# A change to a kernel

A Trainium2 kernel in raw Bass. Each change is traced through the code before it is run; then its result is given, and at the end why.

## The inputs

The reference program's inputs, by name, type and shape:

~~~text
L0_attn_hidden_states: float32 [2, 2048, 256]
L0_attn_Wq: float32 [256, 256]
L0_attn_bq: float32 [256]
L0_attn_Wk: float32 [256, 256]
L0_attn_bk: float32 [256]
L0_attn_Wv: float32 [256, 256]
L0_attn_bv: float32 [256]
L0_ffn_W_r: float32 [256, 256]
L0_ffn_W_k: float32 [256, 256]
L0_ffn_W_v: float32 [256, 256]
L0_ffn_mu_r: float32 [256]
L0_ffn_mu_k: float32 [256]
~~~

## The kernel

This version passes the check below. Parts that the changes do not touch are left out, as marked.

~~~python
import itertools
from contextlib import ExitStack
import numpy as np
import concourse.bass as bass
from concourse import mybir
F32 = mybir.dt.float32
BF16 = mybir.dt.bfloat16
ALU = mybir.AluOpType
ACT = mybir.ActivationFunctionType
AX = mybir.AxisListType
BATCH, SEQ, DIM = 2, 2048, 256
HEADS, HEAD_DIM = 16, 16
PAIRS = HEAD_DIM // 2
P = 128
CHUNKS = DIM // P
TOK = 512
HALF = SEQ // 2
BLOCKS = SEQ // TOK
TILES = SEQ // P
TPB = TOK // P
ALL_HEADS = BATCH * HEADS
LAST = ALL_HEADS - 1
A_GROUPS = BATCH * BLOCKS
PARTS = 3
BAND_GROUPS = [(a, PARTS - a) for a in range(PARTS)]
LOADS = 2 * PARTS
ROWS = sum(reps for _, reps in BAND_GROUPS) * HEAD_DIM
ROWS_M = ROWS + PARTS
VCOLS = 32
SCALE = float(HEAD_DIM) ** -0.5
EPS = 1e-5
DMA = 16
QUAD = 4
QUADS = ALL_HEADS // QUAD
QUAD_ROWS = QUAD * HEAD_DIM
QUAD_STEPS = 6
STACKS = 4
STAGES = 8
UNITS = TILES * BLOCKS
SCORE_BANKS = 3
PV_CREDIT = 2
RING_CREDIT = 2
MAX_UNITS = 2 * TILES
LEAD = 3
EARLY = 2 * LEAD
NEG_CYCLE = TILES - LEAD + 1
CTX_BUFS = 2
R_AHEAD = 2
FLIPS = 4 * 4
POOL_BLOCKS = 2
RECIP_CYCLE = 4
STAT_HEAD, STAT_CYCLE = HEADS + 1, 8
FLIP_HEAD, FLIP_CYCLES = HEADS + 8, (6, 10)
MIXED_BUFS = 3
GATE_BUFS = 3
POOL_OUT = BLOCKS
END = A_GROUPS - 1
LATE = TPB - 2
def projections():
    for b in range(BATCH):
        first = b * QUADS // BATCH
        yield from (("qk", first, n) for n in range(BLOCKS))
        if b == 0:
            yield from (("v", b, n) for n in range(TILES // 2))
        yield from (("qk", g, n) for g in range(first + 1, first + QUADS // BATCH) for n in range(BLOCKS))
        if b > 0:
            yield from (("v", b, n) for n in range(TILES // 2))
WORK = list(projections())
EARLY_V = BLOCKS + TILES // 2
BEFORE_MAXIMA = EARLY_V + 1
FIRST_ORDER = [0, 1, BLOCKS, 2, 3]
PLACE = {n: place for place, n in enumerate([*FIRST_ORDER, *range(len(FIRST_ORDER), len(WORK))])}
STORED = {(g, n): s for s, (g, n) in enumerate((g, n) for kind, g, n in WORK if kind == "qk" and g > 0)}
def period_ops(h):
    for kt in range(TILES):
        ops = []
        for u in (2 * kt + EARLY, 2 * kt + EARLY + 1):
            if u < MAX_UNITS:
                if h + 1 <= LAST:
                    ops.append(("max", h + 1, u))
                    if u == MAX_UNITS - 1:
                        ops.append(("cut", h + 1, 0))
            elif h + 2 <= LAST:
                ops.append(("max", h + 2, u - MAX_UNITS))
        if 0 < h < LAST and kt == 0:
            ops.insert(1, ("turn", h - 1, 0))
        if 0 < h < LAST and kt == RECIP_CYCLE:
            ops.append(("recip", h - 1, 0))
        if kt == STAT_CYCLE and 0 <= h - STAT_HEAD < POOL_BLOCKS * TPB:
            ops.append(("stat", h - STAT_HEAD, 0))
        flip = (h - FLIP_HEAD) * len(FLIP_CYCLES)
        if kt in FLIP_CYCLES and 0 <= flip < POOL_BLOCKS * TPB:
            ops.append(("flip", flip + FLIP_CYCLES.index(kt), 0))
        yield ops
OPENING = [("max", 0, u) for u in range(MAX_UNITS)] + [("cut", 0, 0)]
OPENING += [("max", 1, 0), ("max", 1, 1), ("neg", 0, 0)] + [("max", 1, u) for u in range(2, EARLY)]
HELD_BACK = (("max", 0, MAX_UNITS - 1), ("max", 1, 1), ("max", 1, 2), ("max", 1, 3), ("max", 1, 4))
def ring_len(ops):
    return sum(kind in ("max", "neg") for kind, _, _ in ops)
RING_BASE = [ring_len(OPENING)]
FIRST_NEG_READ = ring_len(OPENING[:OPENING.index(("neg", 0, 0)) + 1])
for _h in range(ALL_HEADS):
    RING_BASE.append(RING_BASE[_h] + sum(ring_len(_ops) for _ops in period_ops(_h)))
RING_TOTAL = RING_BASE[ALL_HEADS]
def neg_place(h):
    return NEG_CYCLE, BLOCKS - 1 if h < LAST else 0
def item(h, kt, j):
    return h * UNITS + kt * BLOCKS + j + h + (h < LAST and (kt, j) >= neg_place(h + 1))
def neg_item(h):
    return item(h - 1, *neg_place(h)) - 1
def stacked(h):
    return DMA * LOADS * (h // STACKS + 1 + (h % STACKS == 0))
def build(nc, x_tok, x_ch, w_qk, b_qk, w_v, b_v, w_rkv, mu, cos_t, sin_t, ident, ident_h, out):
    raw_d = nc.dram_tensor("qk_raw", (QUADS, P, SEQ), F32, kind="Internal").ap()
    with ExitStack() as ctx:
        def sb(name, shape, dt=F32):
            return ctx.enter_context(nc.sbuf_tensor(name, shape, dt))
        def pb(name, shape):
            return ctx.enter_context(nc.psum_tensor(name, shape, F32))
        def sem(name):
            return ctx.enter_context(nc.semaphore(name))
        v_all = sb("v_all", [P, ALL_HEADS, TILES, HEAD_DIM])
        xz = sb("xz", [P, BATCH * TILES * DIM])
        q_stack = sb("q_stack", [P, STACKS, SEQ], BF16)
        k_stack = sb("k_stack", [P, STACKS, SEQ], BF16)
# ... lines 126 to 130 left out
        id16 = sb("id16", [P, P], BF16)
        w_qk_s = sb("w_qk_s", [P, CHUNKS, QUADS // BATCH * P])
        w_v_s = sb("w_v_s", [P, CHUNKS, DIM])
        b_qk_s = sb("b_qk_s", [P, QUADS // BATCH + 1])
        b_v_s = sb("b_v_s", [P, DIM])
        w_rkv_s = sb("w_rkv_s", [P, 3, CHUNKS, DIM])
# ... lines 137 to 145 left out
        eps_s = sb("eps_s", [P, TILES])
        minus_half = sb("minus_half", [P, TILES])
        recip = sb("recip", [P, CTX_BUFS, TILES])
        stats = sb("stats", [P, BATCH * TILES, 6])
        moments = sb("moments", [P, BATCH * TILES, 2])
        rstd = sb("rstd", [P, BATCH * TILES])
        rstd2 = sb("rstd2", [P, BATCH * TILES])
        shift = sb("shift", [P, (A_GROUPS - POOL_OUT) * TPB])
        x_s = xz[:, :].rearrange("p (b c t) -> p b c t", b=BATCH, c=CHUNKS)
        z_all = xz[:, :].rearrange("p (t b d) -> p t b d", b=BATCH, d=DIM)
        stage = probs[:, :, :, :].rearrange("p g j t -> p (g j) t")
        cuts = rope[:, 0:3 * SEQ].bitcast(BF16).rearrange("p (b a t) -> p b a t", b=2, a=PARTS)
# ... lines 158 to 162 left out
        def cut(words):
            a = rope[:, taken[0]:taken[0] + words]
            taken[0] += words
            return a
# ... lines 167 to 196 left out
        w_first_in = sem("w_first_in")
        b_first_in = sem("b_first_in")
        x_first_in = sem("x_first_in")
        w_qk_in = sem("w_qk_in")
        w_v_in = sem("w_v_in")
        b_v_in = sem("b_v_in")
        tables_in = [sem(f"tables_in{i}") for i in range(BLOCKS)]
# ... lines 204 to 228 left out
        neg_ready = sem("neg_ready")
        neg_step = sem("neg_step")
        neg_cut = sem("neg_cut")
        recip_ready = sem("recip_ready")
        ctx_ready = sem("ctx_ready")
        x_tok_in = sem("x_tok_in")
        z_ready = sem("z_ready")
        c_in = sem("c_in")
        c_small = sem("c_small")
        stat_step = sem("stat_step")
        moments_ready = sem("moments_ready")
        eps_added = sem("eps_added")
        rstd_ready = sem("rstd_ready")
        rstd2_ready = sem("rstd2_ready")
        y_pool_ready = sem("y_pool_ready")
        flip_ready = sem("flip_ready")
        y_landed = [sem(f"y_landed{n}") for n in range(BLOCKS)]
        y_late_ready = sem("y_late_ready")
        y_ready = sem("y_ready")
        y_turned = sem("y_turned")
        y_ch_ready = sem("y_ch_ready")
        edge_ready = sem("edge_ready")
        prev_ready = sem("prev_ready")
        mixed_ready = sem("mixed_ready")
        r_ready = sem("r_ready")
# ... lines 254 to 267 left out
        def after(eng, signal, count):
            if count > 0:
                eng.wait_ge(signal, count)
        def half_of(i):
            return slice(i * HALF, (i + 1) * HALF)
        def block_of(n):
            return slice(n * TOK, (n + 1) * TOK)
        def z_tile(tile):
            return z_all[:, tile % TILES, tile // TILES, :]
        def z_block(n):
            t = n % BLOCKS * TPB
            return z_all[:, t:t + TPB, n // BLOCKS, :]
        @block.sync
        def _(sp):
            def load_x(n):
                b, t = n // BLOCKS, n % BLOCKS * TOK
                sp.dma_start(x_s[:, b, :, t:t + TOK], x_ch[:, :, n * TOK:(n + 1) * TOK].rearrange("c p t -> p c t"))\
                    .then_inc(x_in[n], DMA)
            def load_part(h, part, t):
# ... lines 287 to 290 left out
                for a, reps in BAND_GROUPS:
                    rows = slice(first * HEAD_DIM, (first + reps) * HEAD_DIM)
                    first += reps
                    if a == part:
                        sp.dma_start(q_stack[rows, buf, t], q[:, a:a + 1, :].broadcast_to([HEAD_DIM, reps, t.stop - t.start]))\
# ... lines 296 to 300 left out
            def load_stacks(h):
                for part in range(PARTS):
                    yield from load_part(h, part, slice(0, SEQ))
            def store_raw(n):
                _, g, t = WORK[n]
                s = STORED[g, t]
                sp.wait_ge(evacuated, n - BLOCKS + 1)
                sp.dma_start(raw_d[g, :, t * TOK:(t + 1) * TOK], stage[:, s % STAGES, :])\
                    .then_inc(stage_out[s % STAGES], DMA)
            def load_raw(g):
                for n in range(BLOCKS):
                    s = STORED[g, n]
                    sp.wait_ge(stage_out[s % STAGES], (s // STAGES + 1) * DMA)
                if g == 1:
                    sp.wait_ge(low_ready, BLOCKS)
                else:
                    sp.wait_ge(quad_ready, g - 1)
                sp.dma_start(raw, raw_d[g, :, :]).then_inc(raw_in, DMA)
                for e in range(2):
                    sp.dma_start(swapped[e::2, :], raw_d[g, 1 - e::2, :]).then_inc(raw_in, DMA)
            def load_neg(h):
                if h == 0:
                    sp.wait_ge(ring_freed, RING_CREDIT + FIRST_NEG_READ)
                else:
                    sp.wait_ge(exps_done, SCORE_BANKS + neg_item(h) + 1)
                sp.dma_start(q_stack[ROWS:ROWS_M, h % STACKS, :], neg_rows[0:PARTS * TILES, :])\
                    .then_inc(neg_in[h % STACKS], DMA)
            for c, signal in enumerate((x_first_in, x_in[0])):
                sp.dma_start(x_s[:, 0, c, 0:TOK], x_ch[c, :, 0:TOK]).then_inc(signal, DMA)
            def load_tables(n):
                t = block_of(n)
                sp.dma_start(cos_s[:, t], cos_t[:, t]).then_inc(tables_in[n], DMA)
                sp.dma_start(sin_s[:, t], sin_t[:, t]).then_inc(tables_in[n], DMA)
            load_tables(0)
            load_x(1)
            sp.dma_start(w_v_s[:, :, :], w_v.rearrange("(c p) n -> p c n", p=P)).then_inc(w_v_in, DMA)
            load_tables(1)
            for n in range(2, BLOCKS):
                load_x(n)
                load_tables(n)
            for dst, src, signal in (
                    (w_qk_s[:, :, P:], w_qk.rearrange("(c p) m -> p c m", p=P)[:, :, P:], w_qk_in),
                    (b_v_s[:, :], b_v.partition_broadcast(P), b_v_in),
                    (id32[:, :], ident, ident_in), (id16[:, :], ident_h, ident_in)):
                sp.dma_start(dst, src).then_inc(signal, DMA)
            for i in range(2):
                for part, signal in enumerate((high_ready, mid_ready, low_ready)):
                    sp.wait_ge(signal, 2 * (i + 1))
                    for _ in load_part(0, part, half_of(i)):
                        pass
            for n in range(BLOCKS, A_GROUPS):
                load_x(n)
            others = (x for h in range(1, QUAD) for x in load_stacks(h))
            for n, (kind, g, t) in enumerate(WORK):
                if kind == "qk" and g > 0:
                    store_raw(n)
                    for _ in range(2):
                        next(others, None)
                    if (g, t) == (1, BLOCKS - 1):
                        load_raw(1)
            load_neg(0)
            sp.wait_ge(evacuated, len(WORK) - BLOCKS)
            for b in range(BATCH):
                sp.dma_start(z_all[:, :, b, :], x_tok[b * SEQ:(b + 1) * SEQ, :].rearrange("(t p) d -> p t d", p=P))\
                    .then_inc(x_tok_in, DMA)
            sp.dma_start(w_rkv_s[:, :, :, :], w_rkv.rearrange("w (c p) n -> p w c n", p=P)).then_inc(c_in, DMA)
            sp.dma_start(mu_s[:, :, :], mu).then_inc(c_in, DMA)
            def land(n):
                sp.wait_ge(flip_ready, (n + 1) * TPB)
                after(sp, edge_ready, n if n > 1 else 0)
                src = flipped_y[:, n % 2, :].rearrange("p (m b t) -> p b m t", m=CHUNKS * TPB, t=VCOLS)
                dst = y_ch[:, n % 2].rearrange("p c (q a t) -> p a (c q) t", q=TPB, t=VCOLS)
                for a in range(P // VCOLS):
                    for b in range(P // VCOLS):
                        sp.dma_start(dst[b * VCOLS:(b + 1) * VCOLS, a], src[a * VCOLS:(a + 1) * VCOLS, b])\
                            .then_inc(y_landed[n], DMA)
            for h in range(LAST):
                load_neg(h + 1)
                if h % QUAD == 0 and 2 + h // QUAD < QUADS:
                    load_raw(2 + h // QUAD)
                if h + STACKS < ALL_HEADS:
# ... lines 382 to 398 left out
            for q in range(LATE, TPB):
                sp.wait_ge(last_ready, q - LATE + 1)
                sp.dma_start(out_t[:, END * TPB + q, :], z_block(END)[:, q]).then_inc(out_done, DMA)
            sp.wait_ge(out_done, DMA * (END + 1 + TPB - LATE))
        @block.tensor
        def _(pe):
            pe.sem_inc(pv_done, PV_CREDIT)
            def project(n):
# ... lines 407 to 412 left out
                if kind == "qk":
                    b, t = a * BATCH // QUADS, i * TOK
                    m = a % (QUADS // BATCH) * P
                    if n == 0:
                        pe.wait_ge(w_first_in, DMA)
                        pe.wait_ge(x_first_in, DMA)
                    else:
                        pe.wait_ge(x_in[b * BLOCKS + i], DMA)
                    if (a, i) == (1, 0):
                        pe.wait_ge(w_qk_in, DMA)
                    for c in range(CHUNKS):
                        if n == 0 and c > 0:
# ... lines 425 to 428 left out
                else:
                    if (a, i) == (0, 0):
                        pe.wait_ge(w_v_in, DMA)
                    pe.wait_ge(x_in[a * BLOCKS + i // 2], DMA)
                    for k in range(2):
# ... lines 434 to 453 left out
            def negatives(h, bank):
                pe.wait_ge(neg_cut, h + 1)
                rows = neg_cuts[:, :, :].rearrange("p a t -> p (a t)")
                for g in range(0, PARTS * TILES, VCOLS):
                    top = min(g + VCOLS, PARTS * TILES)
                    mm = pe.matmul(bank[g:top, 0:P], rows[:, g:top], id16[:, :], start=True, stop=True)
                return mm
            def ring_ops(ops, k):
                for kind, h, unit in ops:
                    if kind == "max":
                        yield from maximum(k, h, unit)
                        k += 1
                    elif kind == "neg":
                        pe.wait_ge(ring_freed, k + 1)
                        negatives(h, ring_ps[k % 2]).then_inc(ring_filled, 1)
                        k += 1
                        yield
            def pv(h, kt):
                for j in range(BLOCKS):
                    pe.wait_ge(exps_done, SCORE_BANKS + item(h, kt, j) + 1)
                    mm = pe.matmul(pv_ps[j * VCOLS:(j + 1) * VCOLS, :], v_aug[:, h % 2, kt, :],
                                   probs[:, kt % 2, j, :], start=kt == 0, stop=kt == TILES - 1,
                                   skip_group_check=True)
                mm.then_inc(pv_done, 1)
            def turn(n):
                pe.wait_ge(y_ready, n - BLOCKS + 1)
                if n == BLOCKS:
                    pe.wait_ge(gate_ready, R_AHEAD)
                after(pe, y_ch_ready, n - BLOCKS)
                for c in range(CHUNKS):
                    for q in range(TPB):
                        mm = pe.transpose(turn_ps[:, c * TOK + q * P:c * TOK + (q + 1) * P],
                                          y_blk[n][:, q, c * P:(c + 1) * P], id32[:, :])
                mm.then_inc(y_turned, 1)
# ... lines 488 to 502 left out
            def period(h):
# ... lines 504 to 534 left out
                if h == LAST:
                    for _ in first_r:
                        pass
            def pv_before(h, kt):
                if kt > 0:
                    if kt == 1:
                        if h == 0:
                            pe.wait_ge(evacuated, len(WORK) - BLOCKS)
                        pe.wait_ge(v_aug_ready, h + 1)
                        after(pe, pv_turned, h)
                    pv(h, kt - 1)
                elif h > 0:
                    pv(h - 1, TILES - 1)
# ... lines 548 to 581 left out
            def project_key(n):
                pe.wait_ge(mixed_ready, n + 1)
                if n == END - 1:
                    pe.wait_ge(y_ch_ready, BLOCKS)
                elif n == END:
                    pe.wait_ge(relu_ready, CHUNKS * (n - 1))
                else:
# ... lines 589 to 594 left out
            def last_value():
                pe.wait_ge(key_ready, END + 1)
                for q in range(TPB):
                    if q % (TPB - 1) == 0:
                        pe.wait_ge(gated_ready, 2 * END - 1 + (q > 0))
                    for c in range(CHUNKS):
                        mm = pe.matmul(last_value_ps[q][:, 0:DIM], key_act[:, END % 2, c, q * P:(q + 1) * P],
                                       w_rkv_s[:, 2, c, :], start=c == 0, stop=c == CHUNKS - 1)
                    mm.then_inc(kv_ready, 1)
            project_key(0)
            for n in range(END - 2):
                if BLOCKS <= n + R_AHEAD + 1 < A_GROUPS:
                    turn(n + R_AHEAD + 1)
                for _ in project_r(n + R_AHEAD, P):
                    pass
                value(n)
                project_key(n + 1)
            for n in (END - 2, END - 1):
                project_key(n + 1)
                value(n)
            for _ in project_r(END, P):
                pass
            last_value()
        @block.scalar
        def _(act):
            act.dma_start(w_qk_s[:, :, 0:P], w_qk.rearrange("(c p) m -> p c m", p=P)[:, :, 0:P]).then_inc(w_first_in, DMA)
            act.dma_start(b_qk_s[:, :], b_qk).then_inc(b_first_in, DMA)
            act.wait_ge(b_first_in, DMA)
            def take(n):
                kind, a, i = WORK[n]
                bank = banks[n]
                act.wait_ge(projected, PLACE[n] + 1)
                if kind == "v":
                    dst = v_all[:, a * HEADS:(a + 1) * HEADS, 2 * i:2 * i + 2, :].rearrange("p h t d -> p t h d")
                    ins = act.copy(dst, bank.rearrange("p (t h d) -> p t h d", t=2, d=HEAD_DIM))
                else:
                    q = a % (QUADS // BATCH)
                    s = STORED[a, i]
                    after(act, stage_out[s % STAGES], s // STAGES * DMA)
                    dst = stage[:, s % STAGES, :]
                    ins = act.activation(dst, bank, ACT.Identity, bias=b_qk_s[:, q:q + 1])
                ins.then_inc(evacuated, 1)
            def cut_high(n):
                t = block_of(n)
                act.wait_ge(rot_ready, n + 1)
                act.activation(cuts[:, 0, 0, t], raw[:, t], ACT.Copy).then_inc(high_ready, 1)
            def cut_mid(n):
                t = block_of(n)
                act.wait_ge(rest_ready, n + 1)
                act.activation(cuts[:, 0, 1, t], raw[:, t], ACT.Copy).then_inc(mid_ready, 1)
# ... lines 645 to 662 left out
            def period(h):
                for kt in range(TILES):
                    act.wait_ge(pv_done, h * TILES + kt + 1)
                    for j in range(BLOCKS):
                        if h < LAST and (kt, j) == neg_place(h + 1):
                            copy_neg(h + 1)
                        n = item(h, kt, j)
                        act.wait_ge(scores_ready, n + 1)
                        act.activation(probs[:, kt % 2, j, :], score_ps[n % SCORE_BANKS][:, :], ACT.Exp,
                                       scale=SCALE).then_inc(exps_done, 1)
            def copy_neg(h):
                n = neg_item(h)
                act.wait_ge(scores_ready, n + 1)
                act.wait_ge(neg_in[(h - 1) % STACKS], ((h - 1) // STACKS + 1) * DMA)
                act.copy(neg_rows[0:PARTS * TILES, :], score_ps[n % SCORE_BANKS][0:PARTS * TILES, 0:P])\
                    .then_inc(exps_done, 1)
            for h in range(ALL_HEADS):
                period(h)
            def take_turned(n):
                act.wait_ge(y_turned, n - BLOCKS + 1)
                act.wait_ge(edge_ready, n)
                for c in range(CHUNKS):
                    ins = act.copy(y_ch[:, n % 2, c, :], turn_ps[:, c * TOK:(c + 1) * TOK])
                ins.then_inc(y_ch_ready, 1)
                act.wait_ge(y_ch_ready, n - BLOCKS + 1)
                act.wait_ge(mixed_ready, n)
                for w in range(2):
                    for c in range(CHUNKS):
                        ins = act.mul(prev_part[:, w, c, 1:], y_ch[:, n % 2, c, 0:TOK - 1], mu_c[:, w, c:c + 1])
                ins.then_inc(prev_ready, 1)
            def sigmoid(n):
                act.wait_ge(r_ready, n + 1)
                after(act, gated_ready, 2 * (n - GATE_BUFS + 1))
                act.activation(gate[:, n % GATE_BUFS].rearrange("p t d -> p (t d)"), r_ps[n][:, :], ACT.Sigmoid)\
                    .then_inc(gate_ready, 1)
            def last_sigmoid(half):
                t = slice(2 * half, 2 * half + 2)
                act.wait_ge(r_ready, END + half + 1)
                act.activation(gate[:, END % GATE_BUFS, t].rearrange("p t d -> p (t d)"),
                               r_ps[END][:, half * TOK:(half + 1) * TOK], ACT.Sigmoid).then_inc(gate_ready, 1)
            def take_key(n):
                act.wait_ge(k_ready, n + 1)
                after(act, key_ready, n)
                for c, o in enumerate(key_ps[n]):
                    act.activation(relu[:, c, :], o, ACT.Relu).then_inc(relu_ready, 1)
                after(act, kv_ready, 2 * (n - 1))
                for c in range(CHUNKS):
                    act.wait_ge(relu_ready, CHUNKS * n + c + 1)
                    ins = act.activation(key_act[:, n % 2, c, :], relu[:, c, :], ACT.Square)
                ins.then_inc(key_ready, 1)
            def finish_tiles(n, count):
                act.wait_ge(shift_ready, n - POOL_OUT + 1)
                first, column = n * TPB, (n - POOL_OUT) * TPB
                for q in range(count):
                    act.activation(z_tile(first + q), z_tile(first + q), ACT.Identity,
                                   bias=shift[:, column + q:column + q + 1],
                                   scale=rstd2[:, first + q:first + q + 1]).then_inc(act_out, 1)
            act.wait_ge(c_small, 1)
            act.wait_ge(ones_set, 2)
            for landed in y_landed:
                act.wait_ge(landed, FLIPS * DMA)
            for n in range(R_AHEAD):
                sigmoid(n)
            take_key(0)
            for n in range(A_GROUPS - 1):
                if BLOCKS <= n + R_AHEAD + 1 < A_GROUPS:
                    take_turned(n + R_AHEAD + 1)
                if n + R_AHEAD < END:
                    sigmoid(n + R_AHEAD)
                take_key(n + 1)
                if n > POOL_OUT:
                    finish_tiles(n - 1, TPB)
            for half in range(2):
                last_sigmoid(half)
            finish_tiles(END - 1, TPB)
            finish_tiles(END, LATE)
            act.wait_ge(act_out, (END - POOL_OUT) * TPB + LATE)
            act.dma_start(out.rearrange("(t p) d -> p t d", p=P)[:, END * TPB:END * TPB + LATE, :], z_block(END)[:, 0:LATE])\
                .then_inc(out_done, DMA)
        @block.gpsimd
        def _(pool):
            pool.memset(k_stack[ROWS:ROWS_M, :, :], 1.0).then_inc(ones_set, 1)
            pool.wait_ge(ones_set, 1)
            pool.memset(zeros[:, :], 0.0)
            pool.memset(eps_s[:, :], EPS)
            pool.memset(minus_half[:, :], -0.5)
            pool.memset(v_aug[:, :, :, HEAD_DIM + 1:VCOLS], 0.0)
            pool.memset(v_aug[:, :, :, HEAD_DIM:HEAD_DIM + 1], 1.0).then_inc(ones_set, 1)
            pool.wait_ge(ones_set, 2)
            def lay_v(h):
                if h > 1:
                    pool.wait_ge(pv_done, PV_CREDIT + (h - 1) * TILES)
                d = h % HEADS * HEAD_DIM
                pool.tensor_tensor(v_aug[:, h % 2, :, 0:HEAD_DIM], v_all[:, h],
                                   b_v_s[:, d:d + HEAD_DIM].unsqueeze(1).broadcast_to([P, TILES, HEAD_DIM]), ALU.add)\
                    .then_inc(v_aug_ready, 1)
            def cut_maxima(h):
                pool.wait_ge(neg_ready, h + 1)
                pool.tensor_tensor(neg_cuts[:, 0, :], neg_max[:, :], zeros[:, :], ALU.add).then_inc(neg_step, 1)
                pool.wait_ge(neg_step, h * 3 + 1)
                pool.tensor_tensor(neg_rest[:, :], neg_max[:, :], neg_cuts[:, 0, :], ALU.subtract).then_inc(neg_step, 1)
                pool.wait_ge(neg_step, h * 3 + 2)
                pool.tensor_tensor(neg_cuts[:, 1, :], neg_rest[:, :], zeros[:, :], ALU.add).then_inc(neg_step, 1)
                pool.wait_ge(neg_step, h * 3 + 3)
                pool.tensor_tensor(neg_cuts[:, 2, :], neg_rest[:, :], neg_cuts[:, 1, :], ALU.subtract)\
                    .then_inc(neg_cut, 1)
            def add_context(h):
                pool.wait_ge(recip_ready, h + 1)
                after(pool, z_ready, h)
                pool.tensor_tensor(ctx_part[:, :, :], ctx_turn[:, h % CTX_BUFS, :, 0:HEAD_DIM],
                                   recip[:, h % CTX_BUFS].unsqueeze(2).broadcast_to([P, TILES, HEAD_DIM]), ALU.mult)\
                    .then_inc(ctx_ready, 1)
                pool.wait_ge(ctx_ready, h + 1)
                z = z_heads[:, :, h, :]
                pool.tensor_tensor(z, z, ctx_part[:, :, :], ALU.add).then_inc(z_ready, 1)
            def turn_quad(g):
                pool.wait_ge(raw_in, 3 * g * DMA)
                pool.tensor_tensor(raw, raw, cos_s, ALU.mult).then_inc(quad_step, 1)
                pool.tensor_tensor(swapped, swapped, sin_s, ALU.mult).then_inc(quad_step, 1)
            def cut_quad_high(g):
                base = (g - 1) * QUAD_STEPS
                pool.wait_ge(quad_step, base + 2)
                pool.tensor_tensor(raw, raw, swapped, ALU.add).then_inc(quad_step, 1)
                if g > 1:
                    for b in range(STACKS):
                        pool.wait_ge(stack_in[b], stacked((g - 2) * QUAD + b))
                pool.wait_ge(quad_step, base + 3)
                pool.tensor_copy(cuts[:, g % 2, 0, :], raw).then_inc(quad_step, 1)
            def cut_quad_mid(g):
                base = (g - 1) * QUAD_STEPS
                pool.wait_ge(quad_step, base + 4)
                pool.tensor_tensor(raw, raw, cuts[:, g % 2, 0, :], ALU.subtract).then_inc(quad_step, 1)
                pool.wait_ge(quad_step, base + 5)
                pool.tensor_copy(cuts[:, g % 2, 1, :], raw).then_inc(quad_step, 1)
            def cut_quad_low(g):
                pool.wait_ge(quad_step, g * QUAD_STEPS)
                pool.tensor_tensor(cuts[:, g % 2, 2, :], raw, cuts[:, g % 2, 1, :], ALU.subtract).then_inc(quad_ready, 1)
            eps_count = [0]
            def inverse(dst, lo, hi, count, signal):
                pool.wait_ge(moments_ready, count)
                pool.tensor_tensor(dst[:, lo:hi], moments[:, lo:hi, 1], eps_s[:, 0:hi - lo], ALU.add).then_inc(eps_added, 1)
                eps_count[0] += 1
                pool.wait_ge(eps_added, eps_count[0])
                pool.tensor_tensor(dst[:, lo:hi], dst[:, lo:hi], minus_half[:, 0:hi - lo], ALU.pow).then_inc(signal, 1)
            def normalise(n):
                pool.wait_ge(rstd_ready, n + 1)
                for q in range(TPB):
                    tile = n * TPB + q
                    ins = pool.tensor_scalar(y_blk[n][:, q, :], z_tile(tile), moments[:, tile, 0:1],
                                             rstd[:, tile:tile + 1], ALU.subtract, ALU.mult)
                ins.then_inc(y_pool_ready, 1)
# ... lines 814 to 824 left out
            pool.wait_ge(evacuated, len(WORK) - BLOCKS)
            pool.wait_ge(x_tok_in, BATCH * DMA)
            z_heads = z_all.rearrange("p t b (h d) -> p t (b h) d", d=HEAD_DIM)
            cut_maxima(1)
            for h in range(ALL_HEADS - 2):
# ... lines 830 to 840 left out
                add_context(h)
                for n in range(POOL_BLOCKS):
                    if h == STAT_HEAD + (n + 1) * TPB - 1:
                        inverse(rstd, n * TPB, (n + 1) * TPB, (n + 1) * TPB, rstd_ready)
                        normalise(n)
                if h + 2 < LAST:
                    cut_maxima(h + 2)
            add_context(LAST - 1)
            for n in range(POOL_BLOCKS, BLOCKS):
                inverse(rstd, n * TPB, (n + 1) * TPB, (n + 1) * TPB, rstd_ready)
            add_context(LAST)
            for n in range(BLOCKS, A_GROUPS):
                inverse(rstd, n * TPB, (n + 1) * TPB, (n + 1) * TPB, rstd_ready)
            def invert_out(lo, hi):
                inverse(rstd2, lo, hi, BATCH * TILES + hi, rstd2_ready)
            for n in range(POOL_OUT):
                invert_out(n * TPB, (n + 1) * TPB)
                pool.wait_ge(rstd2_ready, n + 1)
                for tile in range(n * TPB, (n + 1) * TPB):
                    ins = pool.tensor_scalar(z_tile(tile), z_tile(tile), moments[:, tile, 0:1],
                                             rstd2[:, tile:tile + 1], ALU.subtract, ALU.mult)
                ins.then_inc(out_ready, 1)
            for n in range(POOL_OUT, END):
                invert_out(n * TPB, (n + 1) * TPB)
            for q in range(TPB - 1):
                pool.wait_ge(gated_ready, 2 * END + q + 1)
                pool.tensor_tensor(z_tile(END * TPB + q), gated[:, q], y_blk[END][:, q], ALU.add).then_inc(last_added, 1)
            for lo, hi in ((0, LATE), (LATE, 3), (3, 4)):
                invert_out(END * TPB + lo, END * TPB + hi)
        @block.vector
        def _(dve):
            def turn_block(n):
                t, bank = block_of(n), banks[n]
                dve.wait_ge(projected, PLACE[n] + 1)
                dve.stream_shuffle(swapped[:, t], bank, [lane ^ 1 for lane in range(32)]).then_inc(swap_ready, 1)
                if n == 0:
                    dve.wait_ge(b_first_in, DMA)
                dve.wait_ge(tables_in[n], 2 * DMA)
                dve.scalar_tensor_tensor(raw[:, t], bank, b_qk_s[:, 0:1], cos_s[:, t], ALU.add, ALU.mult)\
                    .then_inc(quad0_taken, 1)
                dve.wait_ge(swap_ready, n + 1)
                dve.scalar_tensor_tensor(swapped[:, t], swapped[:, t], b_qk_s[:, QUADS // BATCH:], sin_s[:, t],
                                         ALU.add, ALU.mult).then_inc(products, 1)
                dve.wait_ge(quad0_taken, n + 1)
                dve.wait_ge(products, n + 1)
                dve.tensor_tensor(raw[:, t], raw[:, t], swapped[:, t], ALU.add).then_inc(rot_ready, 1)
            def cut_rest(n):
                t = block_of(n)
                dve.wait_ge(high_ready, n + 1)
                dve.tensor_tensor(raw[:, t], raw[:, t], cuts[:, 0, 0, t], ALU.subtract).then_inc(rest_ready, 1)
            def cut_low(n):
                t = block_of(n)
                dve.wait_ge(mid_ready, n + 1)
                dve.tensor_tensor(cuts[:, 0, 2, t], raw[:, t], cuts[:, 0, 1, t], ALU.subtract).then_inc(low_ready, 1)
# ... lines 895 to 907 left out
            def ring_reads(ops, k):
                for kind, h, unit in ops:
                    if kind == "cut":
                        dve.wait_ge(ring_freed, RING_CREDIT + k)
                        dve.tensor_reduce(neg_max[:, :], tile_max[:, h % 2], AX.X, ALU.max, negate=True)\
                            .then_inc(neg_ready, 1)
                        if h == LAST:
                            cut_last()
                    elif kind == "turn":
                        turn_context(h)
                    elif kind == "recip":
                        invert_sums(h)
                    elif kind == "stat":
                        dve.wait_ge(z_ready, HEADS)
                        tile_stats([h])
                    elif kind == "flip":
                        if h % TPB == 0:
                            dve.wait_ge(y_pool_ready, h // TPB + 1)
                            dve.wait_ge(quad_ready, QUADS - 1)
                        flip(h // TPB, h % TPB)
                    else:
                        slot = ring_ps[k % 2]
                        dve.wait_ge(ring_filled, k + 1)
                        k += 1
                        if kind == "max":
                            if unit == 0:
                                after(dve, neg_ready, h - 1)
# ... lines 935 to 939 left out
            def cut_last():
                dve.wait_ge(neg_ready, LAST + 1)
                dve.wait_ge(neg_cut, LAST)
                dve.tensor_tensor(neg_cuts[:, 0, :], neg_max[:, :], zeros[:, :], ALU.add).then_inc(neg_step, 1)
                dve.wait_ge(neg_step, LAST * 3 + 1)
                dve.tensor_tensor(neg_rest[:, :], neg_max[:, :], neg_cuts[:, 0, :], ALU.subtract).then_inc(neg_step, 1)
                dve.wait_ge(neg_step, LAST * 3 + 2)
                dve.tensor_tensor(neg_cuts[:, 1, :], neg_rest[:, :], zeros[:, :], ALU.add).then_inc(neg_step, 1)
                dve.wait_ge(neg_step, LAST * 3 + 3)
                dve.tensor_tensor(neg_cuts[:, 2, :], neg_rest[:, :], neg_cuts[:, 1, :], ALU.subtract)\
                    .then_inc(neg_cut, 1)
            def turn_context(h):
                dve.wait_ge(pv_done, PV_CREDIT + (h + 1) * TILES)
                after(dve, ctx_ready, h - CTX_BUFS + 1)
                dve.transpose(ctx_turn[:, h % CTX_BUFS].rearrange("p c v -> p (c v)"), pv_ps[:, :]).then_inc(pv_turned, 1)
            def invert_sums(h):
                dve.wait_ge(pv_turned, h + 1)
                dve.reciprocal(recip[:, h % CTX_BUFS], ctx_turn[:, h % CTX_BUFS, :, HEAD_DIM]).then_inc(recip_ready, 1)
            stat_count = [0]
            def tile_stats(tiles):
                base = stat_count[0]
                stat_count[0] += len(tiles)
                for n, tile in enumerate([*tiles, None]):
                    if tile is not None:
                        dve.bn_stats(stats[:, tile, :], z_tile(tile)).then_inc(stat_step, 1)
                    if n:
                        dve.wait_ge(stat_step, base + n)
                        dve.bn_aggr(moments[:, tiles[n - 1], :], stats[:, tiles[n - 1], :]).then_inc(moments_ready, 1)
            def normalise(n):
                dve.wait_ge(rstd_ready, n + 1)
                for q in range(TPB):
                    tile = n * TPB + q
                    ins = dve.tensor_scalar(y_blk[n][:, q, :], z_tile(tile), moments[:, tile, 0:1],
                                            rstd[:, tile:tile + 1], ALU.subtract, ALU.mult)
                ins.then_inc(y_ready if n >= BLOCKS else y_late_ready, 1)
            def flip(n, q):
                turned = flipped_y[:, n % 2, :].rearrange("p (c q d) -> p q c d", c=CHUNKS, q=TPB)
                dve.transpose(turned[:, q], y_blk[n][:, q, :].rearrange("p (c d) -> p c d", c=CHUNKS))\
                    .then_inc(flip_ready, 1)
            def flip_block(n):
                dve.wait_ge(y_late_ready, n - POOL_BLOCKS + 1)
                dve.wait_ge(y_landed[n - 2], FLIPS * DMA)
                for q in range(TPB):
                    flip(n, q)
            def before_tokens(n):
                dve.wait_ge(y_landed[n], FLIPS * DMA)
                after(dve, mixed_ready, n)
                for w in range(2):
                    for c in range(CHUNKS):
                        ins = dve.tensor_scalar(prev_part[:, w, c, 1:], y_ch[:, n % 2, c, 0:TOK - 1], mu_c[:, w, c:c + 1],
                                                None, ALU.mult)
                ins.then_inc(prev_ready, 1)
            def edge(n):
                after(dve, mixed_ready, n)
                if n % BLOCKS == 0:
                    dve.memset(prev_part[:, :, :, 0], 0.0).then_inc(edge_ready, 1)
                else:
                    last_token = y_ch[:, (n + 1) % 2, :, TOK - 1].unsqueeze(1).broadcast_to([P, 2, CHUNKS])
                    dve.tensor_tensor(prev_part[:, :, :, 0], mu_c[:, :, :], last_token, ALU.mult).then_inc(edge_ready, 1)
            def mix(n):
                dve.wait_ge(prev_ready, n + 1)
                dve.wait_ge(edge_ready, n + 1)
                after(dve, k_ready, n - MIXED_BUFS + 1)
                for w in range(2):
                    for c in range(CHUNKS):
                        ins = dve.scalar_tensor_tensor(mixed[:, n % MIXED_BUFS, w, c, :], y_ch[:, n % 2, c, :],
                                                       mu_s[:, w, c:c + 1], prev_part[:, w, c, :],
                                                       ALU.mult, ALU.add)
                ins.then_inc(mixed_ready, 1)
                if n + 1 < A_GROUPS:
                    edge(n + 1)
            def finish(n, half):
                t = slice(2 * half, 2 * half + 2)
                dve.wait_ge(kv_ready, 2 * n + half + 1)
                dve.wait_ge(gate_ready, n + 1)
                dve.tensor_tensor(gated[:, t].rearrange("p t d -> p (t d)"), value_ps[half][:, :],
                                  gate[:, n % GATE_BUFS, t].rearrange("p t d -> p (t d)"), ALU.mult).then_inc(gated_ready, 1)
                dve.wait_ge(gated_ready, 2 * n + half + 1)
                dve.tensor_tensor(z_block(n)[:, t], gated[:, t], y_blk[n][:, t], ALU.add).then_inc(z2_ready, 1)
            def block_stats(n, half):
                dve.wait_ge(z2_ready, 2 * n + half + 1)
                tile_stats(range(n * TPB + 2 * half, n * TPB + 2 * half + 2))
            def shift_out(lo, hi, inverted):
                dve.wait_ge(rstd2_ready, inverted)
                column = lo - POOL_OUT * TPB
                dve.scalar_tensor_tensor(shift[:, column:column + hi - lo], moments[:, lo:hi, 0], -1.0, rstd2[:, lo:hi],
                                         ALU.mult, ALU.mult).then_inc(shift_ready, 1)
            def normalise_out(lo, hi, inverted):
                dve.wait_ge(rstd2_ready, inverted)
                for tile in range(lo, hi):
                    ins = dve.tensor_scalar(z_tile(tile), z_tile(tile), moments[:, tile, 0:1],
                                            rstd2[:, tile:tile + 1], ALU.subtract, ALU.mult)
                ins.then_inc(last_ready, 1)
            def period(h):
                k = RING_BASE[h]
                for ops in period_ops(h):
                    ring_reads(ops, k)
                    k += ring_len(ops)
# ... lines 1038 to 1040 left out
            dve.wait_ge(c_in, 2 * DMA)
            dve.tensor_scalar(mu_c[:, :, :], mu_s[:, :, :], -1.0, 1.0, ALU.mult, ALU.add).then_inc(c_small, 1)
            period(LAST)
            dve.wait_ge(c_small, 1)
# ... lines 1045 to 1060 left out
            dve.wait_ge(z_ready, ALL_HEADS)
            tile_stats(range(TILES, TILES + 2 * TPB))
            normalise(BLOCKS)
            mix(BLOCKS - 1)
            normalise(BLOCKS + 1)
            for n in range(A_GROUPS - 1):
                for half in range(2):
                    finish(n, half)
                if n == 0:
                    tile_stats(range(TILES + 2 * TPB, BATCH * TILES))
                if BLOCKS + n < A_GROUPS:
                    mix(BLOCKS + n)
                for half in range(2):
                    block_stats(n, half)
                if n >= POOL_OUT:
                    shift_out(n * TPB, (n + 1) * TPB, n + 1)
                if BLOCKS + 2 + n < A_GROUPS:
                    normalise(BLOCKS + 2 + n)
            def gate_tile(q):
                dve.wait_ge(kv_ready, 2 * END + q + 1)
                dve.wait_ge(gate_ready, END + 1 + q // 2)
                dve.tensor_tensor(gated[:, q], last_value_ps[q][:, 0:DIM],
                                  gate[:, END % GATE_BUFS, q], ALU.mult).then_inc(gated_ready, 1)
            first = END * TPB
            gate_tile(0)
            gate_tile(1)
            dve.wait_ge(last_added, 1)
            tile_stats([first])
            gate_tile(2)
            dve.wait_ge(last_added, 2)
            tile_stats([first + 1])
            gate_tile(3)
            dve.wait_ge(gated_ready, 2 * END + TPB)
            dve.tensor_tensor(z_tile(first + 3), gated[:, 3], y_blk[END][:, 3], ALU.add).then_inc(z2_ready, 1)
            dve.wait_ge(last_added, 3)
            tile_stats([first + 2])
            shift_out(first, first + LATE, END + 1)
            dve.wait_ge(z2_ready, 2 * END + 1)
            tile_stats([first + 3])
            normalise_out(first + 2, first + 3, END + 2)
            normalise_out(first + 3, first + 4, END + 3)
def rotary_tables():
    inv = np.power(np.float32(10000.0), np.float32(-2.0) * np.arange(PAIRS, dtype=np.float32) / np.float32(HEAD_DIM))
    ang = np.arange(SEQ, dtype=np.float32)[None, :] * inv.astype(np.float32)[:, None]
    cos, sin = np.cos(ang).astype(np.float32), np.sin(ang).astype(np.float32)
    return (np.tile(np.repeat(cos, 2, axis=0), (P // HEAD_DIM, 1)),
            np.tile(np.stack([-sin, sin], axis=1).reshape(HEAD_DIM, SEQ), (P // HEAD_DIM, 1)))
def kernel(**inputs):
    import concourse.bacc as bacc
    from concourse.bass_utils import run_bass_kernel_spmd
    import ml_dtypes
    x = np.asarray(inputs["L0_attn_hidden_states"]).reshape(BATCH * SEQ, DIM)
    wq, wk, wv = (np.asarray(inputs[f"L0_attn_W{n}"]) for n in "qkv")
    bq, bk, bv = (np.asarray(inputs[f"L0_attn_b{n}"]) for n in "qkv")
    quads = [np.arange(q * QUAD_ROWS, (q + 1) * QUAD_ROWS) for q in range(DIM // QUAD_ROWS)]
    cos_t, sin_t = rotary_tables()
    arrays = {
        "x_tok": x,
        "x_ch": np.ascontiguousarray(x.T).reshape(CHUNKS, P, BATCH * SEQ),
        "w_qk": np.concatenate([w[:, q] for q in quads for w in (wq, wk)], axis=1),
        "b_qk": np.stack([np.concatenate([bq[q], bk[q]]) for q in [*quads, quads[0] ^ 1]], axis=1),
        "w_v": wv,
        "b_v": bv,
        "w_rkv": np.stack([np.asarray(inputs[f"L0_ffn_W_{n}"]).T for n in "rkv"]),
        "mu": np.stack([np.asarray(inputs[f"L0_ffn_mu_{n}"]).reshape(CHUNKS, P) for n in "rk"]).transpose(2, 0, 1),
        "cos_t": cos_t,
        "sin_t": sin_t,
        "ident": np.eye(P, dtype=np.float32),
        "ident_h": np.eye(P, dtype=ml_dtypes.bfloat16),
    }
    arrays = {n: np.ascontiguousarray(a) for n, a in arrays.items()}
    nc = bacc.Bacc("TRN2", target_bir_lowering=False, num_devices=1)
    args = [nc.dram_tensor(n, a.shape, mybir.dt.from_np(a.dtype), kind="ExternalInput").ap()
            for n, a in arrays.items()]
    out = nc.dram_tensor("out", (BATCH * SEQ, DIM), F32, kind="ExternalOutput").ap()
    build(nc, *args, out)
    r = run_bass_kernel_spmd(nc, [arrays], core_ids=[0])
    return r.results[0]["out"].reshape(BATCH, SEQ, DIM)
~~~

## The check

Each version is built for the chip and then run in the instruction-level simulator with its race detector on. The run must end, and the outputs must be finite and agree with the reference within bounds. A version can fail by a data race, a semaphore race, a deadlock, NaN or inf, wrong values, a read of memory that it has not written, or a refusal by the build. The simulator fills memory that was never written with NaN and refuses most reads of bytes that still belong to an earlier tile. The race detector takes semaphore waits and drains, with what follows from them, as order. Queue order serves between TensorE's matmuls and transposes, except in the row-tile case below; on another engine it does not order a compute instruction's write after an earlier compute instruction's read, whatever the distance. It also counts as data races, when nothing orders them, two engines on one PSUM bank and 32-partition quadrant, reads included; two matmuls from different row tiles of one tiling mode into one bank and quadrant; and two Pool instructions in which different Q7 cores both read or both write the same 16 partitions, the cores being counted from each operand's start partition. A wait on an engine's compute instruction covers its earlier compute instructions. Most reads of SBUF or PSUM bytes last written under another tensor's name are refused, padding included.

## Change 1, to the kernel above

~~~diff
--- before.py
+++ after.py
@@ -49,7 +49,7 @@
 FLIPS = 4 * 4
 POOL_BLOCKS = 2
 RECIP_CYCLE = 4
-STAT_HEAD, STAT_CYCLE = HEADS + 1, 8
+STAT_HEAD, STAT_CYCLE, AGGR_CYCLE = HEADS + 1, 7, 9
 FLIP_HEAD, FLIP_CYCLES = HEADS + 8, (6, 10)
 MIXED_BUFS = 3
 GATE_BUFS = 3
@@ -68,7 +68,7 @@
 WORK = list(projections())
 EARLY_V = BLOCKS + TILES // 2
 BEFORE_MAXIMA = EARLY_V + 1
-FIRST_ORDER = [0, 1, BLOCKS, 2, 3]
+FIRST_ORDER = [0, BLOCKS, 1, BLOCKS + 1, 2, 3]
 PLACE = {n: place for place, n in enumerate([*FIRST_ORDER, *range(len(FIRST_ORDER), len(WORK))])}
 STORED = {(g, n): s for s, (g, n) in enumerate((g, n) for kind, g, n in WORK if kind == "qk" and g > 0)}
 def period_ops(h):
@@ -87,10 +87,12 @@
         if 0 < h < LAST and kt == RECIP_CYCLE:
             ops.append(("recip", h - 1, 0))
         if kt == STAT_CYCLE and 0 <= h - STAT_HEAD < POOL_BLOCKS * TPB:
-            ops.append(("stat", h - STAT_HEAD, 0))
+            ops.insert(1, ("stat", h - STAT_HEAD, 0))
+        if kt == AGGR_CYCLE and 0 <= h - STAT_HEAD < POOL_BLOCKS * TPB:
+            ops.insert(1, ("aggr", h - STAT_HEAD, 0))
         flip = (h - FLIP_HEAD) * len(FLIP_CYCLES)
         if kt in FLIP_CYCLES and 0 <= flip < POOL_BLOCKS * TPB:
-            ops.append(("flip", flip + FLIP_CYCLES.index(kt), 0))
+            ops.insert(1, ("flip", flip + FLIP_CYCLES.index(kt), 0))
         yield ops
 OPENING = [("max", 0, u) for u in range(MAX_UNITS)] + [("cut", 0, 0)]
 OPENING += [("max", 1, 0), ("max", 1, 1), ("neg", 0, 0)] + [("max", 1, u) for u in range(2, EARLY)]
@@ -110,7 +112,7 @@
     return item(h - 1, *neg_place(h)) - 1
 def stacked(h):
     return DMA * LOADS * (h // STACKS + 1 + (h % STACKS == 0))
-def build(nc, x_tok, x_ch, w_qk, b_qk, w_v, b_v, w_rkv, mu, cos_t, sin_t, ident, ident_h, out):
+def build(nc, x_tok, x_ch, w_first, w_qk, b_qk, w_v, b_v, w_rkv, mu, cos_t, sin_t, ident, ident_h, out):
     raw_d = nc.dram_tensor("qk_raw", (QUADS, P, SEQ), F32, kind="Internal").ap()
     with ExitStack() as ctx:
         def sb(name, shape, dt=F32):
@@ -238,6 +240,7 @@
         stat_step = sem("stat_step")
         moments_ready = sem("moments_ready")
         eps_added = sem("eps_added")
+        last_eps = sem("last_eps")
         rstd_ready = sem("rstd_ready")
         rstd2_ready = sem("rstd2_ready")
         y_pool_ready = sem("y_pool_ready")
@@ -332,14 +335,15 @@
                 sp.dma_start(cos_s[:, t], cos_t[:, t]).then_inc(tables_in[n], DMA)
                 sp.dma_start(sin_s[:, t], sin_t[:, t]).then_inc(tables_in[n], DMA)
             load_tables(0)
+            sp.dma_start(b_qk_s[:, :], b_qk).then_inc(b_first_in, DMA)
+            sp.dma_start(w_v_s[:, :, :], w_v.rearrange("(c p) n -> p c n", p=P)).then_inc(w_v_in, DMA)
             load_x(1)
-            sp.dma_start(w_v_s[:, :, :], w_v.rearrange("(c p) n -> p c n", p=P)).then_inc(w_v_in, DMA)
             load_tables(1)
             for n in range(2, BLOCKS):
                 load_x(n)
                 load_tables(n)
             for dst, src, signal in (
-                    (w_qk_s[:, :, P:], w_qk.rearrange("(c p) m -> p c m", p=P)[:, :, P:], w_qk_in),
+                    (w_qk_s[:, :, P:], w_qk.rearrange("(c p) m -> p c m", p=P), w_qk_in),
                     (b_v_s[:, :], b_v.partition_broadcast(P), b_v_in),
                     (id32[:, :], ident, ident_in), (id16[:, :], ident_h, ident_in)):
                 sp.dma_start(dst, src).then_inc(signal, DMA)
@@ -617,8 +621,7 @@
             last_value()
         @block.scalar
         def _(act):
-            act.dma_start(w_qk_s[:, :, 0:P], w_qk.rearrange("(c p) m -> p c m", p=P)[:, :, 0:P]).then_inc(w_first_in, DMA)
-            act.dma_start(b_qk_s[:, :], b_qk).then_inc(b_first_in, DMA)
+            act.dma_start(w_qk_s[:, :, 0:P], w_first).then_inc(w_first_in, DMA)
             act.wait_ge(b_first_in, DMA)
             def take(n):
                 kind, a, i = WORK[n]
@@ -706,6 +709,9 @@
                 for c, o in enumerate(key_ps[n]):
                     act.activation(relu[:, c, :], o, ACT.Relu).then_inc(relu_ready, 1)
                 after(act, kv_ready, 2 * (n - 1))
+                if n < 2:
+                    act.wait_ge(y_landed[n], FLIPS * DMA)
+                    act.wait_ge(y_landed[n + 2], FLIPS * DMA)
                 for c in range(CHUNKS):
                     act.wait_ge(relu_ready, CHUNKS * n + c + 1)
                     ins = act.activation(key_act[:, n % 2, c, :], relu[:, c, :], ACT.Square)
@@ -719,8 +725,6 @@
                                    scale=rstd2[:, first + q:first + q + 1]).then_inc(act_out, 1)
             act.wait_ge(c_small, 1)
             act.wait_ge(ones_set, 2)
-            for landed in y_landed:
-                act.wait_ge(landed, FLIPS * DMA)
             for n in range(R_AHEAD):
                 sigmoid(n)
             take_key(0)
@@ -865,8 +869,11 @@
             for q in range(TPB - 1):
                 pool.wait_ge(gated_ready, 2 * END + q + 1)
                 pool.tensor_tensor(z_tile(END * TPB + q), gated[:, q], y_blk[END][:, q], ALU.add).then_inc(last_added, 1)
-            for lo, hi in ((0, LATE), (LATE, 3), (3, 4)):
+            for lo, hi in ((0, LATE), (LATE, 3)):
                 invert_out(END * TPB + lo, END * TPB + hi)
+            tile = A_GROUPS * TPB - 1
+            pool.wait_ge(last_eps, 1)
+            pool.tensor_tensor(rstd2[:, tile:], rstd2[:, tile:], minus_half[:, 0:1], ALU.pow).then_inc(rstd2_ready, 1)
         @block.vector
         def _(dve):
             def turn_block(n):
@@ -919,7 +926,10 @@
                         invert_sums(h)
                     elif kind == "stat":
                         dve.wait_ge(z_ready, HEADS)
-                        tile_stats([h])
+                        dve.bn_stats(stats[:, h, :], z_tile(h)).then_inc(stat_step, 1)
+                    elif kind == "aggr":
+                        dve.wait_ge(stat_step, h + 1)
+                        dve.bn_aggr(moments[:, h, :], stats[:, h, :]).then_inc(moments_ready, 1)
                     elif kind == "flip":
                         if h % TPB == 0:
                             dve.wait_ge(y_pool_ready, h // TPB + 1)
@@ -955,7 +965,7 @@
             def invert_sums(h):
                 dve.wait_ge(pv_turned, h + 1)
                 dve.reciprocal(recip[:, h % CTX_BUFS], ctx_turn[:, h % CTX_BUFS, :, HEAD_DIM]).then_inc(recip_ready, 1)
-            stat_count = [0]
+            stat_count = [POOL_BLOCKS * TPB]
             def tile_stats(tiles):
                 base = stat_count[0]
                 stat_count[0] += len(tiles)
@@ -1097,6 +1107,8 @@
             shift_out(first, first + LATE, END + 1)
             dve.wait_ge(z2_ready, 2 * END + 1)
             tile_stats([first + 3])
+            dve.wait_ge(moments_ready, 2 * BATCH * TILES)
+            dve.tensor_scalar(rstd2[:, first + 3:], moments[:, first + 3:, 1], EPS, None, ALU.add).then_inc(last_eps, 1)
             normalise_out(first + 2, first + 3, END + 2)
             normalise_out(first + 3, first + 4, END + 3)
 def rotary_tables():
@@ -1117,7 +1129,8 @@
     arrays = {
         "x_tok": x,
         "x_ch": np.ascontiguousarray(x.T).reshape(CHUNKS, P, BATCH * SEQ),
-        "w_qk": np.concatenate([w[:, q] for q in quads for w in (wq, wk)], axis=1),
+        "w_first": np.concatenate([wq[:, quads[0]], wk[:, quads[0]]], axis=1).reshape(CHUNKS, P, P).transpose(1, 0, 2),
+        "w_qk": np.concatenate([w[:, q] for q in quads[1:] for w in (wq, wk)], axis=1),
         "b_qk": np.stack([np.concatenate([bq[q], bk[q]]) for q in [*quads, quads[0] ^ 1]], axis=1),
         "w_v": wv,
         "b_v": bv,
~~~

### Trace

1. Inventory, in diff order.
- Constants: `STAT_CYCLE` 8 to 7, new `AGGR_CYCLE` 9.
- `FIRST_ORDER` becomes [0, 4, 1, 5, 2, 3], which moves `PLACE` and the counts waited for on `projected`.
- `period_ops`: "stat" and "flip" go to index 1, new kind "aggr".
- `build` takes `w_first`. New semaphore `last_eps`.
- Sync queue: `b_qk_s` load moves there from Activation; the `w_v_s` load goes before `load_x(1)`; the `w_qk_s[:, :, P:]` source is now the whole `w_qk`.
- Activation: `w_qk_s[:, :, 0:P]` comes from `w_first`; the four leading `y_landed` waits go; `take_key(n)` for n < 2 waits on `y_landed[n]` and `y_landed[n + 2]` before Square.
- Pool: the last tile's inverse is one pow behind `last_eps`. Vector: stat and aggr split, `stat_count` starts at 8, and a `tensor_scalar` writes `rstd2[:, 31:]`.
- Host: `w_first` and a narrower `w_qk`.

2. Weights. `QUADS` = 8, so `w_qk_s` is [128, 2, 512]. Its tail `P:` is [128, 2, 384]. The host `w_qk` joins three quads of 64 + 64 columns, which is 384. `w_first` is [256, 128] reshaped to (2, 128, 128) and transposed to [p, c, m], the same layout as `w_qk_s[:, :, 0:P]`. The dict order x_tok, x_ch, w_first, w_qk matches the signature. The waits `w_first_in` and `w_qk_in` each still see one 16. Shapes and values agree.

3. Bias load. Does every reader wait? Activation keeps `act.wait_ge(b_first_in, DMA)`, and Vector waits in `turn_block(0)`. One DMA increments it, so 16 is the full count that the Trainium skill's DMA page asks for. Closed.

4. Projection order. `PLACE`: 0→0, 4→1, 1→2, 5→3, 2→4, 3→5, and 6→6 onward. `take(5)` waits for projected 4, `turn_block(1)` for 3, `turn_block(3)` for 6. Does item 4, now second, read x before both chunks are in? `project(0)` waits `x_first_in`, and the V branch waits `x_in[0]` itself, which is chunk 1; `project(0)` precedes it on the same queue. Item 5 has i = 1 and i // 2 = 0, so it needs only `x_in[0]` and the `w_v_in` wait of item 4. Item 1 waits `x_in[1]`. Is there a cycle? None of these loads depends on a projection. The bank table, the body of `project` and the PE loop over the order are left out; whether `banks[5]` differs from banks 0 to 4 is not printed. Nothing printed shows a clash.

5. Schedule kinds. Stats run for h = 17..24 at kt 7, where u = 20, 21; aggr at kt 9, u = 24, 25; flips for h = 24..27 at kt 6 and 10. Each kt has two max entries, so index 1 lies between them. `ring_len` counts only "max" and "neg", so `RING_BASE` is unchanged. The printed `ring_ops` ignores unknown kinds, and `ring_reads` has an "aggr" branch before its else, so aggr never reaches the slot code.

6. Statistics counts. Head 17: bn_stats(tile 0) takes `stat_step` to 1; aggr waits 1. A middle one, h = 20: tile 3, step 4, wait 4. Last, h = 24: tile 7, step 8, wait 8. Later `tile_stats` starts at base 8, equal to the semaphore. The wait between bn_stats and bn_aggr covers the same-engine read that the Trainium skill's Vector page says DRAIN does not make safe. Pool needs `moments_ready` 4 after `add_context(20)`, which itself needs the reciprocal in period 21; aggr of tile 3 comes in period 20. For the second block, 8 is reached in period 24 and used after `add_context(24)`, whose reciprocal is in period 25. No cycle.

7. Can moving the waits ahead of the second max deadlock? `z_ready` 16 needs `add_context(15)`, fed by the period-16 reciprocal. `y_pool_ready` 1 at h = 24 needs `normalise(0)` on Pool, fed in period 21; `y_pool_ready` 2 at h = 26 needs period 25. `quad_ready` 7 rests on partly unseen Pool lines, but `load_raw(7)` is issued at sync h = 20, and no cut, recip or turn lies between the old and new places within kt 6. The one delayed max feeds PE ring progress and the later cut. Closed.

8. Removed `y_landed` waits. What did they protect? The `land` DMAs read `flipped_y[:, n % 2]` and write `y_ch[:, n % 2]`. The new waits match parity: `key_act[:, 0]` waits landings 0 and 2, `key_act[:, 1]` waits 1 and 3. Both halves hold 1024 fp32 words, consistent with an overlay; the allocation is left out. Landing 2 also orders the Vector flips of block 2, through `flip_ready` in `land`. After `take_key(1)` Activation has seen all four, so everything from n = 1 of its loop is as before.

9. What comes before that point, apart from the Square of key 0: sigmoids 0, 1, 2, and the Relu writes of keys 0 and 1. They write `gate` and `relu`. Could these lie over `flipped_y` or `y_ch`? Their allocations are left out, so this cannot be settled; no printed line puts them there. `take_turned(4)` writes `y_ch[:, 0]` after `edge_ready` 4, meaning `edge(3)`, behind `mix(2)`. It runs in the loop at n = 1, hence after `take_key(1)` and all four landings.

10. Can the later landing waits hang? Landings formerly completed before Activation did any of this work, so they need nothing from it. Delaying those waits adds no edge into a landing.

11. Last tile. `moments_ready` total: 32 first-pass tiles, 28 from blocks 0 to 6, then 4, giving 64 = `2 * BATCH * TILES`. Vector waits 64 after `tile_stats([31])`, writes `rstd2[:, 31:]` as [128, 1] with an immediate EPS, and increments `last_eps`. Pool waits 1 and raises it in place to -0.5 with `minus_half[:, 0:1]`. Pool's preceding inverse is tile 30, waiting 63, reached before. Vector's `shift_out(28, 30, 8)` waits for Pool's inverse at 62, which does not use `last_eps`. No cycle.

12. `rstd2_ready`: 7 after n = 6, then 8, 9, 10. `normalise_out` waits 9 and 10. The old path had an `eps_added` wait between the last two pows; now none. Could 10's increment satisfy the wait for 9? Both come from one engine: the Trainium skill's PSUM page calls the GpSimd queue strict FIFO, and its GPSIMD page says an instruction completes only when all eight cores are done. The two touch different columns and start at the same partition, so no core crosses another's partitions. `last_added` is counted likewise, by consecutive Pool instructions with only Vector waits between. Closed.

13. Weighing. No printed line gives a fault. The riskiest new access is the Square write into `key_act` while landings may be in flight, closed by `act.wait_ge(y_landed[n + 2], FLIPS * DMA)` and its partner for the same half. What remains is the unseen placement of `gate` and `relu`, and of `banks[5]`. The forecast is a pass.

Verdict before the run: it passes the check (chance of passing: 86 in 100).

### Result

The version passed the check. It also gave the right result on a Trainium2 chip.

## Why change 1 passed

A near version failed with a semaphore race:

~~~text
SemaphoreRace: DVE (I-33856) increments semaphore 167:eps_added from 17 to 18 and is not ordered after Pool (I-31026)'s wait for it >= 17, which can be met by Pool (I-31024) (incremented it to 17) and also by this update: on hardware the wait may pass after either.
~~~

From that version to this one:

~~~diff
--- before.py
+++ after.py
@@ -241,4 +241,5 @@
         moments_ready = sem("moments_ready")
         eps_added = sem("eps_added")
+        last_eps = sem("last_eps")
         rstd_ready = sem("rstd_ready")
         rstd2_ready = sem("rstd2_ready")
@@ -872,5 +873,5 @@
                 invert_out(END * TPB + lo, END * TPB + hi)
             tile = A_GROUPS * TPB - 1
-            pool.wait_ge(eps_added, eps_count[0] + 1)
+            pool.wait_ge(last_eps, 1)
             pool.tensor_tensor(rstd2[:, tile:], rstd2[:, tile:], minus_half[:, 0:1], ALU.pow).then_inc(rstd2_ready, 1)
         @block.vector
@@ -1108,5 +1109,5 @@
             tile_stats([first + 3])
             dve.wait_ge(moments_ready, 2 * BATCH * TILES)
-            dve.tensor_scalar(rstd2[:, first + 3:], moments[:, first + 3:, 1], EPS, None, ALU.add).then_inc(eps_added, 1)
+            dve.tensor_scalar(rstd2[:, first + 3:], moments[:, first + 3:, 1], EPS, None, ALU.add).then_inc(last_eps, 1)
             normalise_out(first + 2, first + 3, END + 2)
             normalise_out(first + 3, first + 4, END + 3)
~~~

The fragile place is the last tile's epsilon add, which moves to the Vector engine and in the near version brought a second engine into a count that was Pool's own. `inverse` increments `eps_added` once per call: 8 calls for `rstd`, 7 for `rstd2` of blocks 0 to 6, then 2 in the final loop, making 17. Its last wait is therefore for 17.

In the near version Vector also incremented `eps_added` and Pool waited for `eps_count[0] + 1`, which is 18. Vector gets there after `dve.wait_ge(moments_ready, 2 * BATCH * TILES)`, which orders it after statistics but neither after Pool's wait for 17 in the tile-30 inverse nor after Pool's own increment to 17, which that wait counts. With the count at 16, either Pool's own add or Vector's could meet that wait. The message says so: `Pool (I-31026)'s wait for it >= 17` can be met by `Pool (I-31024)` and by `DVE (I-33856)`.

Here Vector increments `last_eps` and Pool runs `pool.wait_ge(last_eps, 1)`. Each of these two semaphores has one incrementing engine, and `last_eps` has one increment and one wait. The deciding rule, which the message applies: an increment that a wait does not count, but that could meet it in place of one that it counts, must be ordered after that wait or after the increments that it counts.

The trace in hindsight. The forecast was right.

Step 11 comes nearest to the deciding place: it follows `last_eps` from Vector's write to Pool's pow and excludes a cycle. It checks data order and deadlock, but never asks why `eps_added` could not serve. Step 12 asks whether a later increment could meet an earlier wait only of `rstd2_ready` and `last_added`. The count of 17 and its exposed wait are missing, so the main risk is closed only in part.

Steps 4, 7, 8 and 9 rest partly on left-out lines: the bank table and `project`, Pool's quad schedule, and the allocations of `gate`, `relu`, `key_act`, `flipped_y` and `y_ch`. The pass settles the doubts about `banks[5]` and those overlays for the checker, and the chip's result was right.

To carry over. When one step of a chain counted on a semaphore moves to another engine, check whether its increment could meet an earlier wait of the first engine; a separate semaphore with one increment and one wait rules that out.
